# Hot-table hi/lo split: a second copy of the high part in PSUM for the subtract, with the PSUM banks regrouped into two three-bank tensors

A Trainium2 kernel in raw Bass, reviewed for correctness before it was run.

## The reference

~~~python
import numpy as np
import jax
import jax.numpy as jnp
def _softmax(x, axis=-1):
    return jax.nn.softmax(x, axis=axis)
def _gelu(x):
    return jax.nn.gelu(x, approximate=True)
def _silu(x):
    return jax.nn.silu(x)
def _sigmoid(x):
    return jax.nn.sigmoid(x)
def _layernorm(x, axis=-1, eps=1e-05):
    m = jnp.mean(x, axis=axis, keepdims=True)
    v = jnp.var(x, axis=axis, keepdims=True)
    return (x - m) / jnp.sqrt(v + eps)
def _scatter_add(tgt, idx, src, axis=0):
    return tgt.at[idx].add(src)
def _segment_sum(src, seg, n):
    return jax.ops.segment_sum(src, seg, n)
kernel_name = 'mk_dlrm_tower_d1_rec_r8_455df3'
def setup_inputs(seed: int=0):
    np.random.seed(seed)
    _w = jnp.asarray
    def _rec_inputs():
        import jax
        import jax.numpy as jnp
        _tk = jax.random.key(seed)
        dense_ctx = jax.random.normal(jax.random.fold_in(_tk, 190), (2048, 16), jnp.float32)
        ids = jnp.stack([jax.random.randint(jax.random.fold_in(_tk, 200 + f), (2048,), 0, v, jnp.int32) for f, v in enumerate([1000, 1250, 125000, 1250, 1250, 1000, 12500, 12500, 1000, 1250, 1250, 12500, 1000, 1250, 1000, 1000, 1250, 1000, 1250, 12500, 1250, 1000, 12500, 12500, 12500, 12500, 1250])], axis=1)
        tbl_0 = 0.05 * jax.random.normal(jax.random.fold_in(_tk, 500 + 0), (1000, 128), jnp.float32)
        tbl_1 = 0.05 * jax.random.normal(jax.random.fold_in(_tk, 500 + 1), (1250, 128), jnp.float32)
        tbl_2 = 0.05 * jax.random.normal(jax.random.fold_in(_tk, 500 + 2), (125000, 128), jnp.float32)
        tbl_3 = 0.05 * jax.random.normal(jax.random.fold_in(_tk, 500 + 3), (1250, 128), jnp.float32)
        tbl_4 = 0.05 * jax.random.normal(jax.random.fold_in(_tk, 500 + 4), (1250, 128), jnp.float32)
        tbl_5 = 0.05 * jax.random.normal(jax.random.fold_in(_tk, 500 + 5), (1000, 128), jnp.float32)
        tbl_6 = 0.05 * jax.random.normal(jax.random.fold_in(_tk, 500 + 6), (12500, 128), jnp.float32)
        tbl_7 = 0.05 * jax.random.normal(jax.random.fold_in(_tk, 500 + 7), (12500, 128), jnp.float32)
        tbl_8 = 0.05 * jax.random.normal(jax.random.fold_in(_tk, 500 + 8), (1000, 128), jnp.float32)
        tbl_9 = 0.05 * jax.random.normal(jax.random.fold_in(_tk, 500 + 9), (1250, 128), jnp.float32)
        tbl_10 = 0.05 * jax.random.normal(jax.random.fold_in(_tk, 500 + 10), (1250, 128), jnp.float32)
        tbl_11 = 0.05 * jax.random.normal(jax.random.fold_in(_tk, 500 + 11), (12500, 128), jnp.float32)
        tbl_12 = 0.05 * jax.random.normal(jax.random.fold_in(_tk, 500 + 12), (1000, 128), jnp.float32)
        tbl_13 = 0.05 * jax.random.normal(jax.random.fold_in(_tk, 500 + 13), (1250, 128), jnp.float32)
        tbl_14 = 0.05 * jax.random.normal(jax.random.fold_in(_tk, 500 + 14), (1000, 128), jnp.float32)
        tbl_15 = 0.05 * jax.random.normal(jax.random.fold_in(_tk, 500 + 15), (1000, 128), jnp.float32)
        tbl_16 = 0.05 * jax.random.normal(jax.random.fold_in(_tk, 500 + 16), (1250, 128), jnp.float32)
        tbl_17 = 0.05 * jax.random.normal(jax.random.fold_in(_tk, 500 + 17), (1000, 128), jnp.float32)
        tbl_18 = 0.05 * jax.random.normal(jax.random.fold_in(_tk, 500 + 18), (1250, 128), jnp.float32)
        tbl_19 = 0.05 * jax.random.normal(jax.random.fold_in(_tk, 500 + 19), (12500, 128), jnp.float32)
        tbl_20 = 0.05 * jax.random.normal(jax.random.fold_in(_tk, 500 + 20), (1250, 128), jnp.float32)
        tbl_21 = 0.05 * jax.random.normal(jax.random.fold_in(_tk, 500 + 21), (1000, 128), jnp.float32)
        tbl_22 = 0.05 * jax.random.normal(jax.random.fold_in(_tk, 500 + 22), (12500, 128), jnp.float32)
        tbl_23 = 0.05 * jax.random.normal(jax.random.fold_in(_tk, 500 + 23), (12500, 128), jnp.float32)
        tbl_24 = 0.05 * jax.random.normal(jax.random.fold_in(_tk, 500 + 24), (12500, 128), jnp.float32)
        tbl_25 = 0.05 * jax.random.normal(jax.random.fold_in(_tk, 500 + 25), (12500, 128), jnp.float32)
        tbl_26 = 0.05 * jax.random.normal(jax.random.fold_in(_tk, 500 + 26), (1250, 128), jnp.float32)
        _rk = jax.random.fold_in(_tk, 7)
        W_top1 = 0.0521996 * jax.random.normal(jax.random.fold_in(_tk, 801), (367, 512), jnp.float32)
        W_top2 = 0.0441942 * jax.random.normal(jax.random.fold_in(_tk, 802), (512, 256), jnp.float32)
        W_top3 = 0.0625 * jax.random.normal(jax.random.fold_in(_tk, 803), (256, 1), jnp.float32)
        b_top1 = jnp.zeros((512,), jnp.float32)
        b_top2 = jnp.zeros((256,), jnp.float32)
        return (dense_ctx, ids, tbl_0, tbl_1, tbl_2, tbl_3, tbl_4, tbl_5, tbl_6, tbl_7, tbl_8, tbl_9, tbl_10, tbl_11, tbl_12, tbl_13, tbl_14, tbl_15, tbl_16, tbl_17, tbl_18, tbl_19, tbl_20, tbl_21, tbl_22, tbl_23, tbl_24, tbl_25, tbl_26, W_top1, b_top1, W_top2, b_top2, W_top3)
    dense_ctx, ids, tbl_0, tbl_1, tbl_2, tbl_3, tbl_4, tbl_5, tbl_6, tbl_7, tbl_8, tbl_9, tbl_10, tbl_11, tbl_12, tbl_13, tbl_14, tbl_15, tbl_16, tbl_17, tbl_18, tbl_19, tbl_20, tbl_21, tbl_22, tbl_23, tbl_24, tbl_25, tbl_26, W_top1, b_top1, W_top2, b_top2, W_top3 = _rec_inputs()
    def _L0_rec_setup():
        import jax, jax.numpy as jnp
        import numpy as np
        def _tri_indices(num_feas):
            return np.array([i * num_feas + j for j in range(1, num_feas) for i in range(j)], dtype=np.int32)
        key = jax.random.key(seed)
        batch, num_feas, embed_dim = (2048, 27, 128)
        inputs = jax.random.normal(key, (batch, num_feas, embed_dim), dtype=jnp.float32)
        return {'inputs': inputs, 'num_feas': num_feas}
    _L0_rec_all = _L0_rec_setup()
    _L0_rec_in = {k: v for k, v in _L0_rec_all.items() if k in ()}
    del _L0_rec_all
    return {'dense_ctx': dense_ctx, 'ids': ids, 'tbl_0': tbl_0, 'tbl_1': tbl_1, 'tbl_2': tbl_2, 'tbl_3': tbl_3, 'tbl_4': tbl_4, 'tbl_5': tbl_5, 'tbl_6': tbl_6, 'tbl_7': tbl_7, 'tbl_8': tbl_8, 'tbl_9': tbl_9, 'tbl_10': tbl_10, 'tbl_11': tbl_11, 'tbl_12': tbl_12, 'tbl_13': tbl_13, 'tbl_14': tbl_14, 'tbl_15': tbl_15, 'tbl_16': tbl_16, 'tbl_17': tbl_17, 'tbl_18': tbl_18, 'tbl_19': tbl_19, 'tbl_20': tbl_20, 'tbl_21': tbl_21, 'tbl_22': tbl_22, 'tbl_23': tbl_23, 'tbl_24': tbl_24, 'tbl_25': tbl_25, 'tbl_26': tbl_26, 'W_top1': W_top1, 'b_top1': b_top1, 'W_top2': W_top2, 'b_top2': b_top2, 'W_top3': W_top3}
def reference(dense_ctx, ids, tbl_0, tbl_1, tbl_2, tbl_3, tbl_4, tbl_5, tbl_6, tbl_7, tbl_8, tbl_9, tbl_10, tbl_11, tbl_12, tbl_13, tbl_14, tbl_15, tbl_16, tbl_17, tbl_18, tbl_19, tbl_20, tbl_21, tbl_22, tbl_23, tbl_24, tbl_25, tbl_26, W_top1, b_top1, W_top2, b_top2, W_top3):
    import jax
    import jax.numpy as jnp
    def _L0_rec_ref(inputs, num_feas):
        import jax, jax.numpy as jnp
        import numpy as np
        def _tri_indices(num_feas):
            return np.array([i * num_feas + j for j in range(1, num_feas) for i in range(j)], dtype=np.int32)
        dot = jnp.einsum('bnd,bmd->bnm', inputs, inputs)
        idx = jnp.asarray(_tri_indices(num_feas))
        flat = dot.reshape(inputs.shape[0], num_feas * num_feas)
        return flat[:, idx]
    e = jnp.stack([tbl_0[ids[:, 0]], tbl_1[ids[:, 1]], tbl_2[ids[:, 2]], tbl_3[ids[:, 3]], tbl_4[ids[:, 4]], tbl_5[ids[:, 5]], tbl_6[ids[:, 6]], tbl_7[ids[:, 7]], tbl_8[ids[:, 8]], tbl_9[ids[:, 9]], tbl_10[ids[:, 10]], tbl_11[ids[:, 11]], tbl_12[ids[:, 12]], tbl_13[ids[:, 13]], tbl_14[ids[:, 14]], tbl_15[ids[:, 15]], tbl_16[ids[:, 16]], tbl_17[ids[:, 17]], tbl_18[ids[:, 18]], tbl_19[ids[:, 19]], tbl_20[ids[:, 20]], tbl_21[ids[:, 21]], tbl_22[ids[:, 22]], tbl_23[ids[:, 23]], tbl_24[ids[:, 24]], tbl_25[ids[:, 25]], tbl_26[ids[:, 26]]], axis=1)
    z = _L0_rec_ref(e, 27)
    z = z.reshape(z.shape[0], -1)
    h = jnp.concatenate([z, dense_ctx], axis=1)
    h = jnp.maximum(h @ W_top1 + b_top1, 0.0)
    h = jnp.maximum(h @ W_top2 + b_top2, 0.0)
    y = h @ W_top3
    return y
_drawn_inputs = setup_inputs
def setup_inputs(seed=0):
    import zlib
    import numpy as np
    out = dict(_drawn_inputs(seed))
    spreads = {'b_top1': (0.0, 0.1), 'b_top2': (0.0, 0.1)}
    factors = {}
    for name, (base, spread) in spreads.items():
        noise = np.random.default_rng([zlib.crc32(name.encode()), seed]).standard_normal(out[name].shape)
        drawn = base * np.exp(spread * noise) if base else spread * noise
        out[name] = jnp.asarray(drawn.astype(out[name].dtype))
    for name, factor in factors.items():
        out[name] = (out[name] * factor).astype(out[name].dtype)
    return out
~~~

## The kernel before

This version passed the check below.

~~~python
import concourse.bass as bass
from concourse import mybir
from contextlib import ExitStack
P = 128
BATCH = 2048
NF = 27
ST = 4
NS = BATCH // (ST * P)
TABLE_ROWS = [1000, 1250, 125000, 1250, 1250, 1000, 12500, 12500, 1000, 1250, 1250, 12500, 1000, 1250, 1000, 1000,
              1250, 1000, 1250, 12500, 1250, 1000, 12500, 12500, 12500, 12500, 1250]
HOT = [f for f in range(NF) if TABLE_ROWS[f] == 1000] + [26, 20]
HALF = 18
COLD = [f for f in range(NF) if f not in HOT and f != HALF] + [HALF]
SLOTS = COLD + HOT
NH, NC = len(HOT), len(COLD)
TABLES = HOT + [HALF]
NT = len(TABLES)
CR = 125
CHUNKS = [TABLE_ROWS[f] // CR for f in TABLES]
FROM = [sum(CHUNKS[:h]) for h in range(NT + 1)]
NCH = FROM[NH]
NX = CHUNKS[NH]
CH = max(CHUNKS)
KINDS = sorted(set(CHUNKS))
CR0 = 112
NDIST = (NF - 1) // 2
JC = 9
KC = NF // JC
KP = JC * NDIST
ND = 16
D0 = P - KP
D1 = ND - D0
KROWS = [P, KP + D1 + 1, KP]
H1, H2 = 512, 256
M1, M2 = H1 // P, H2 // P
SC = P // 2
WN = 2 * NF
SG = 32
BS = 8
NB_DOT = SG // BS
RP = NF - 1
SR = NF * RP + 1 + NDIST
TG = 4
NG = -(-NC // TG)
BACK = 3
NGX = (NC - 1) // TG
PART_ROWS = [TG * BACK, NC - 1 - TG * BACK]
ROWS_IN = [0, 1, 2, 0]
NI = 4
NO = 4
NB = 4
PLACE = [h % NB for h in range(NH)] + [3]
BEFORE = [max([g for g in range(h) if PLACE[g] == PLACE[h]], default=-1) for h in range(NT)]
LAG1 = 2
LAG2 = 3
STORED = 16 * (4 + 2)
assert ST == 4 and LAG1 < LAG2 < ST and NCH % NO == 0 and NH % 2 == 0 and NX == 10 and NGX == BACK + 1 == NG - 1
def pair_rows():
    rows = []
    for j in range(NF):
        for d in range(1, NDIST + 1):
            if j + d < NF:
                of = j, j + d
            elif j < NF - 1:
                of = j + 1, j + d - RP
            else:
                of = 0, NDIST + d
            a, b = SLOTS[of[0]], SLOTS[of[1]]
            hi, lo = max(a, b), min(a, b)
            rows.append(hi * (hi - 1) // 2 + lo)
    return rows
def dlrm_tower(nc, x):
    fp32, f32r, i32 = mybir.dt.float32, mybir.dt.float32r, mybir.dt.int32
    ALU = mybir.AluOpType
    ACT = mybir.ActivationFunctionType
    with ExitStack() as ctx:
        def sb(name, shape, dt=fp32):
            return ctx.enter_context(nc.sbuf_tensor(name, shape, dt))
        def ps(name, shape):
            return ctx.enter_context(nc.psum_tensor(name, shape, fp32))
        def sem(name):
            return ctx.enter_context(nc.semaphore(name))
        eT = sb("eT", [P, 2, P // 2, NF + NH, 2])
        table_hi = sb("table_hi", [CR, FROM[NT], P], f32r)
        table_lo = sb("table_lo", [CR, FROM[NT], P], f32r)
        rows = [sb(f"rows{i}", [P, NC, P]) for i in range(max(ROWS_IN) + 1)]
        hot_ids = [sb(f"hot_ids{i}", [P, ST * P], i32) for i in range(NI)]
        half_ids = sb("half_ids", [P, ST * P], i32)
        onehot = sb("onehot", [CR, NO, ST * P], f32r)
        row_number = sb("row_number", [P, len(KINDS), CH])
        cold_ids = sb("cold_ids", [P, NS * ST, NC], i32)
        ident = sb("ident", [P, P])
        dots = [sb(f"dots{i}", [P, WN, SG]) for i in range(2)]
        zT = [sb(f"zT{i}", [P, KC, P]) for i in range(2)]
        w1 = sb("w1", [P, KC, H1])
        w2 = sb("w2", [P, M1, H2])
        w3 = sb("w3", [P, M2])
        b2 = sb("b2", [P, M2])
        h1 = sb("h1", [P, M1, P])
        h2 = sb("h2", [P, M2, P])
        results = sb("results", [1, 2, P])
        y = [results[:, i, :] for i in range(2)]
        places = [dots[0][0:CR, :, :].rearrange("p i g -> p (i g)"), dots[1][0:CR, :, :].rearrange("p i g -> p (i g)"),
                  w2[0:CR, :, :].rearrange("p c n -> p (c n)"), w1[0:CR, :, :].rearrange("p c n -> p (c n)")]
        staging = [places[PLACE[h]][:, 0:CHUNKS[h] * P].rearrange("p (c d) -> p c d", d=P) for h in range(NT)]
        scratch = [nc.dram_tensor(f"dots_scratch{i}", (SR, P), fp32, kind="Internal").ap() for i in range(2)]
        ps_hot = [ps(f"ps_hot{i}", [P, ST * P]) for i in range(2)]
        ps_tr = [ps(f"ps_tr{i}", [P, TG, P]) for i in range(2)]
        ps_dot = [ps(f"ps_dot{i}", [P, ST * P]) for i in range(2)]
        ps_h1 = ps("ps_h1", [P, M1, P])
        ps_h2 = ps("ps_h2", [P, 4, P])
        last_h1 = [ps_hot[0][:, 0:P], ps_hot[1][:, 0:P], ps_tr[0][:, 0, :], ps_tr[1][:, 0, :]]
        last_h2 = [ps_dot[0][:, 0:P], ps_h1[:, 0, :]]
        banks = [ps_hot[0], ps_hot[1], ps_dot[0], ps_dot[1]]
        cold_ids_ready = [sem(f"cold_ids_ready{part}") for part in range(2)]
        hot_ids_ready = [sem(f"hot_ids_ready{i}") for i in range(NI)]
        raw_ready = [sem(f"raw_ready{h}") for h in range(NT)]
        first_ready = [sem(f"first_ready{part}") for part in range(2)]
        w1_ready = sem("w1_ready")
        w2_ready = sem("w2_ready")
        w3_ready = sem("w3_ready")
        b2_ready = sem("b2_ready")
        dense_ready = [sem(f"dense_ready{i}") for i in range(2)]
        row_number_ready = sem("row_number_ready")
        ident_zero = sem("ident_zero")
        ident_ready = sem("ident_ready")
        cleared = sem("cleared")
        hi_ready = sem("hi_ready")
        lo_ready = sem("lo_ready")
        onehot_ready = sem("onehot_ready")
        onehot_used = sem("onehot_used")
        half_ids_ready = sem("half_ids_ready")
        half_onehot_ready = sem("half_onehot_ready")
        half_onehot_used = sem("half_onehot_used")
        half_read = sem("half_read")
        hot_read = [sem(f"hot_read{i}") for i in range(2)]
        rows_ready = [[sem(f"rows_ready{t}_{part}") for part in range(2)] for t in range(ST)]
        transposed = [sem(f"transposed{t}") for t in range(ST)]
        tr_read = [sem(f"tr_read{i}") for i in range(2)]
        dot_done = sem("dot_done")
        dot_read = [sem(f"dot_read{i}") for i in range(2)]
        dots_stored = [sem(f"dots_stored{i}") for i in range(2)]
        z_ready = [sem(f"z_ready{i}") for i in range(2)]
        l1_done = sem("l1_done")
        h1_ready = sem("h1_ready")
        l2_done = sem("l2_done")
        h2_ready = sem("h2_ready")
        l3_done = sem("l3_done")
        l1_part_done = sem("l1_part_done")
        h1_part_ready = [sem(f"h1_part_ready{i}") for i in range(2)]
        l2_part_done = sem("l2_part_done")
        h2_part_ready = sem("h2_part_ready")
        y_ready = sem("y_ready")
        y_stored = [sem(f"y_stored{i}") for i in range(2)]
        z_last = [sem(f"z_last{c}") for c in range(KC)]
        sync_waited = sem("sync_waited")
        block = ctx.enter_context(nc.Block())
        def tile(n, t):
            return ST * n + t
        def uses(n, t):
            return (ST // 2) * n + t // 2
        def column0(t):
            return NH * (t // 2)
        def bank_reads(n, t, k):
            return 2 * tile(n, t) + k // 2
        def copy_products(copy, i, k):
            of = banks[k][:, 0:BS * WN].rearrange("p (g w) -> p w g", w=WN)
            return copy(dots[i][:, :, BS * k:BS * k + BS], of)
        def landed(n, part, final):
            return 16 * (PART_ROWS[part] * (n + 1) + (final and part == 1))
        def groups(final):
            return NG if final else NGX
        def tr_pair(t, g, final):
            return (groups(final) * t + g) % 2
        def bank_uses(n, t, g, final):
            return (NGX * ST // 2) * n + (groups(final) * t + g) // 2
        def banks_through(n, t, pair, final):
            return (NGX * ST // 2) * n + (groups(final) * (t + 1) + 1 - pair) // 2
        def hot_uses(n, h):
            return (NH // 2) * n + h // 2
        def ids_uses(n, h):
            return len(range(h % NI, NH, NI)) * n + h // NI
        def chunks(h):
            return range(FROM[h], FROM[h + 1])
        def parts(h):
            return 2 if h == 0 else 1
        def part_of(h, part):
            size = CHUNKS[h] // parts(h)
            return size * part, size * (part + 1)
        def splits(h, part=1):
            return part + 1 if h == 0 else h + 2
        def in_table(table, h, part):
            a, b = part_of(h, part)
            return table[:, FROM[h] + a:FROM[h] + b]
        def halves(n, c):
            return NX * (2 * n + c)
        def behind(n, t, lag):
            return (n, t - lag) if t >= lag else (n - 1, ST + t - lag)
        LAST = [(NS - 1, t) for t in range(ST)]
        def group(g):
            return range(TG * g, min(TG * g + TG, NC))
        def load_table(engine, h, part=0):
            a, b = part_of(h, part)
            of = x["hot"][h].rearrange("(p c) d -> p c d", p=CR)
            for at in (slice(0, CR0), slice(CR0, CR)):
                engine.dma_start(staging[h][at, a:b], of[at, a:b])\
                      .then_inc(raw_ready[h] if h else first_ready[part], 16)
        def store_dots(engine, i, groups):
            for s in groups:
                c, b = s // 2, s % 2
                at = SC * c + b
                to = scratch[i][1:1 + NF * RP, SG * s:SG * s + SG].rearrange("(j i) g -> j i g", i=RP)
                engine.dma_start(to, dots[i][at:at + WN - 1:2, NF * b + 1:NF * b + NF, :]).then_inc(dots_stored[i], 16)
        def store_first(engine, i, b):
            to = scratch[i][1 + NF * RP:SR, :].rearrange("i (c b g) -> c b i g", b=2, g=SG)[:, b]
            engine.dma_start(to, dots[i][b:b + SC + 1:SC, NF * b + NF - NDIST:NF * b + NF, :])\
                  .then_inc(dots_stored[i], 16)
        def load_pairs(engine, i, c, signal):
            pairs = bass.AP(scratch[i].tensor, (JC * c * (RP + 1) + 1) * P, [[(RP + 1) * P, JC], [P, NDIST], [1, P]])
            engine.dma_start(zT[i][0:KP, c, :], pairs).then_inc(signal, 16)
        @block.sync
        def _(sp):
            def wait(signal, count):
                sp.wait_ge(signal, count)
                sp.sem_inc(sync_waited, 1)
            def load_hot_ids(n, h):
                ids = x["hot_ids"][h:h + 1, bass.ds(n * (ST * P), ST * P)].rearrange("a s -> (a s)")
                sp.dma_start(hot_ids[h % NI][:, :], ids.partition_broadcast(P))\
                  .then_inc(hot_ids_ready[h % NI], 16)
            def load_half_ids(n):
                ids = x["hot_ids"][NH:NH + 1, bass.ds(n * (ST * P), ST * P)].rearrange("a s -> (a s)")
                sp.dma_start(half_ids[:, :], ids.partition_broadcast(P)).then_inc(half_ids_ready, 16)
            def load_weights():
                sp.wait_ge(lo_ready, splits(NH))
                at = 0
                for c in range(KC):
                    k = KROWS[c] - (c == 1)
                    sp.dma_start(w1[0:k, c, :], x["w1"][at:at + k, :]).then_inc(w1_ready, 16)
                    at += k
                bias_row = w1[KROWS[1] - 1:KROWS[1], 1, :]
                sp.dma_start(bias_row, x["b1"].rearrange("(a n) -> a n", a=1)).then_inc(w1_ready, 16)
                with nc.allow_non_contiguous_dma(reason="256 weights onto the partitions, once"):
                    sp.dma_start(w3[:, :], x["w3"].rearrange("(m p) o -> p (m o)", p=P)).then_inc(w3_ready, 16)
                    sp.dma_start(b2[:, :], x["b2"].rearrange("(m p) -> p m", p=P)).then_inc(b2_ready, 16)
                sp.dma_start(w2[:, :, :], x["w2"].rearrange("(c p) n -> p c n", p=P)).then_inc(w2_ready, 16)
                sp.wait_ge(cleared, 2)
            def supertile(n, first=False, final=False):
                for h in range(NI, NH):
                    if first:
                        sp.wait_ge(lo_ready, splits(BEFORE[h]))
                        load_table(sp, h)
                    wait(onehot_ready, NCH * n + FROM[h - NI + 1])
                    load_hot_ids(n, h)
                if first:
                    sp.wait_ge(lo_ready, splits(BEFORE[NH]))
                    load_table(sp, NH)
                    load_weights()
                if not final:
                    wait(onehot_ready, NCH * (n + 1))
                for t in range(ST):
                    i = t % 2
                    end = final and t == ST - 1
                    samples = bass.ds(tile(n, t) * P, P)
                    wait(z_ready[i], 16 * KC * uses(n, t))
                    wait(dot_read[0], 2 * tile(n, t) + 2)
                    wait(dot_read[1], 2 * tile(n, t) + 2)
                    store_dots(sp, i, range(2) if end else range(4))
                    for b in range(1 if end else 2):
                        store_first(sp, i, b)
                    if not (first and t == 0):
                        wait(l1_done, tile(n, t) - 1)
                    sp.dma_start(zT[i][KP:P, 0, :], x["dense"][0:D0, samples]).then_inc(dense_ready[i], 16)
                    sp.dma_start(zT[i][KP:KP + D1, 1, :], x["dense"][D0:ND, samples]).then_inc(dense_ready[i], 16)
                    if not final:
                        load_hot_ids(n + 1, t)
                    if not final and t == 2:
                        wait(half_onehot_ready, halves(n, 2))
                        load_half_ids(n + 1)
                    wait(dots_stored[i], STORED * (uses(n, t) + 1))
                    for c in range(KC):
                        if not end:
                            load_pairs(sp, i, c, z_ready[i])
                        elif c != 1:
                            load_pairs(sp, i, c, z_last[c])
            sp.dma_start(cold_ids[:, 0:ST, :], x["cold_ids"][:, 0:ST, :]).then_inc(cold_ids_ready[0], 16)
            load_hot_ids(0, 0)
            load_table(sp, 0, 1)
            load_hot_ids(0, 1)
            load_table(sp, 2)
            load_hot_ids(0, 2)
            load_hot_ids(0, 3)
            load_half_ids(0)
            sp.dma_start(cold_ids[:, ST:, :], x["cold_ids"][:, ST:, :]).then_inc(cold_ids_ready[1], 16)
            supertile(0, first=True)
            with sp.Fori(1, NS - 1) as n:
                supertile(n)
            supertile(NS - 1, final=True)
            for i in range(2):
                sp.wait_ge(y_stored[i], 16 * (ST // 2) * NS)
                sp.wait_ge(dots_stored[i], STORED * (ST // 2) * NS)
        @block.gpsimd
        def _(pool):
            pool.iota(row_number[:, 0, :], pattern=[[1, CH]], base=0, channel_multiplier=KINDS[0],
                      allow_small_or_imprecise_dtypes=True).then_inc(row_number_ready, 1)
            pool.iota(row_number[:, 1, :], pattern=[[1, CH]], base=0, channel_multiplier=KINDS[1],
                      allow_small_or_imprecise_dtypes=True).then_inc(row_number_ready, 1)
            pool.memset(ident[:, :], 0.0).then_inc(ident_zero, 1)
            pool.wait_ge(ident_zero, 1)
            pool.affine_select(out=ident[:, :], in_=ident[:, :], compare_op=ALU.not_equal, fill=1.0, base=0,
                               pattern=[[-1, P]], channel_multiplier=1).then_inc(ident_ready, 1)
            for k in range(NS * ST):
                n, t = k // ST, k % ST
                if k in (0, ST):
                    pool.wait_ge(cold_ids_ready[k // ST], 16)
                final = n == NS - 1
                n0, t0 = max([(m, u) for m in range(NS) for u in range(ST) if ROWS_IN[u] == ROWS_IN[t] and (m, u) < (n, t)],
                             default=(-1, 0))
                for f in range(NC if final else NC - 1):
                    g = f // TG
                    if f % TG == 0 and n0 >= 0 and g < groups(n0 == NS - 1):
                        pool.wait_ge(transposed[t0], NGX * n0 + g + 1)
                    pool.indirect_dma_start(
                        out=rows[ROWS_IN[t]][:, f, :], out_offset=None, in_=x["cold"][f][:, :],
                        in_offset=bass.IndirectOffsetOnAxis(ap=cold_ids[:, k, f:f + 1], axis=0),
                    ).then_inc(rows_ready[t][g // BACK], 16)
        @block.vector
        def _(dve):
            def split_low(h, part=0):
                a, b = part_of(h, part)
                dve.wait_ge(hi_ready, splits(h, part))
                dve.tensor_tensor(in_table(table_lo, h, part), staging[h][:, a:b], in_table(table_hi, h, part),
                                  ALU.subtract).then_inc(lo_ready, 1)
            def half_onehots(n, c, pairs):
                dve.wait_ge(half_ids_ready, 16 * (n + 1))
                for j in pairs:
                    if c == 0 and j < NO:
                        dve.wait_ge(onehot_used, NCH * n + NCH - NO + j + 1)
                    elif j >= NO:
                        dve.wait_ge(half_onehot_used, halves(n, c) + 2 * (j - NO + 1))
                    elif j == 0:
                        dve.wait_ge(half_onehot_used, halves(n, c))
                    for b in range(2):
                        k = 2 * j + b
                        row = row_number[0:CR, KINDS.index(CHUNKS[NH]), k:k + 1]
                        dve.tensor_scalar(onehot[:, j % NO, 2 * P * b:2 * P * b + 2 * P],
                                          half_ids[0:CR, 2 * P * c:2 * P * c + 2 * P], row, None, ALU.is_equal)\
                           .then_inc(half_onehot_ready, 1)
            def supertile(n, first=False, final=False):
                if not first:
                    dve.wait_ge(half_onehot_used, halves(n, 0))
                for h in range(NH):
                    if first:
                        split_low(h)
                    dve.wait_ge(hot_ids_ready[h % NI], 16 * (ids_uses(n, h) + 1))
                    for c in chunks(h):
                        if first and h == 0 and c == part_of(0, 1)[0]:
                            split_low(0, 1)
                        if not (first and c < NO):
                            dve.wait_ge(onehot_used, NCH * n + c - NO + 1)
                        k = c - FROM[h]
                        row = row_number[0:CR, KINDS.index(CHUNKS[h]), k:k + 1]
                        dve.tensor_scalar(onehot[:, c % NO, :], hot_ids[h % NI][0:CR, :], row, None,
                                          ALU.is_equal).then_inc(onehot_ready, 1)
                if first:
                    split_low(NH)
                if not final:
                    half_onehots(n, 0, range(NX // 2))
                for t in range(ST):
                    i = t % 2
                    for g in range(groups(final)):
                        if tr_pair(t, g, final) == 1:
                            f = group(g)
                            dve.wait_ge(transposed[t], NGX * n + g + 1)
                            if not (first and t == 0):
                                dve.wait_ge(dot_done, NB_DOT * (tile(n, t) - 1))
                            at = column0(t) + f[0]
                            dve.tensor_copy(eT[:, i, :, at:at + len(f), :],
                                            ps_tr[1][:, 0:len(f), :].rearrange("d f (q b) -> d q f b", b=2))\
                               .then_inc(tr_read[1], 1)
                    if not final and t == 1:
                        half_onehots(n, 1, range(NO))
                    dve.wait_ge(dots_stored[i], STORED * uses(n, t))
                    for k in (0, 2):
                        dve.wait_ge(dot_done, NB_DOT * tile(n, t) + k + 1)
                        copy_products(dve.tensor_copy, i, k).then_inc(dot_read[0], 1)
                    if not final and t == 1:
                        half_onehots(n, 1, range(NO, NX // 2))
            for i in range(2):
                dve.memset(zT[i][96:P, 1, :], 1.0).then_inc(cleared, 1)
            for i in range(2):
                dve.memset(ps_dot[i][:, :], 0.0).then_inc(cleared, 1)
            dve.wait_ge(row_number_ready, 2)
            supertile(0, first=True)
            with dve.Fori(1, NS - 1) as n:
                supertile(n)
            supertile(NS - 1, final=True)
            for m in range(2, M1):
                dve.wait_ge(l1_part_done, m + 1)
                dve.tensor_scalar(h1[:, m, :], last_h1[m], 0.0, None, ALU.max).then_inc(h1_part_ready[1], 1)
        @block.scalar
        def _(act):
            def split_high(h, part=0):
                a, b = part_of(h, part)
                act.wait_ge(raw_ready[h] if h else first_ready[part], 32)
                act.copy(in_table(table_hi, h, part), staging[h][:, a:b]).then_inc(hi_ready, 1)
            def half_out(n, c):
                act.wait_ge(half_onehot_used, halves(n, c) + NX)
                if c:
                    act.wait_ge(dot_done, NB_DOT * (tile(n, 1) + 1))
                at = column0(2 * c) + NC - 1
                act.copy(eT[:, :, :, at, :], ps_hot[0][:, 0:2 * P].rearrange("d (i q b) -> d i q b", i=2, b=2))\
                   .then_inc(half_read, 1)
            def hidden1(n, t):
                act.wait_ge(l1_done, tile(n, t) + 1)
                act.activation(h1[:, :, :], ps_h1[:, :, :], ACT.Relu).then_inc(h1_ready, 1)
            def hidden2(n, t):
                act.wait_ge(l2_done, tile(n, t) + 1)
                for m in range(M2):
                    act.activation(h2[:, m, :], ps_h2[:, m, :], ACT.Relu, bias=b2[:, m:m + 1]).then_inc(h2_ready, 1)
            def output(n, t, ending=False):
                act.wait_ge(l3_done, tile(n, t) + 1)
                if ending:
                    act.wait_ge(y_stored[t % 2], 16 * uses(n, t))
                elif not (isinstance(n, int) and tile(n, t) == 0):
                    before = behind(n, t, 1)
                    act.wait_ge(y_stored[before[1] % 2], 16 * (uses(*before) + 1))
                act.copy(y[t % 2], ps_h2[0:1, M2, :]).then_inc(y_ready, 1)
            def store_y(n, t):
                act.wait_ge(y_ready, tile(n, t) + 1)
                act.dma_start(x["y"][bass.ds(tile(n, t) * P, P), :].rearrange("s o -> o s"), y[t % 2])\
                   .then_inc(y_stored[t % 2], 16)
            def products_out(n, t):
                i = t % 2
                act.wait_ge(dots_stored[i], STORED * uses(n, t))
                for k in (1, 3):
                    act.wait_ge(dot_done, NB_DOT * tile(n, t) + k + 1)
                    copy_products(act.copy, i, k).then_inc(dot_read[1], 1)
            def transposed_out(n, t, g, first):
                f = group(g)
                act.wait_ge(transposed[t], NGX * n + g + 1)
                if not (first and t == 0):
                    act.wait_ge(dot_done, NB_DOT * (tile(n, t) - 1))
                at = column0(t) + f[0]
                act.copy(eT[:, t % 2, :, at:at + len(f), :],
                         ps_tr[0][:, 0:len(f), :].rearrange("d f (q b) -> d q f b", b=2)).then_inc(tr_read[0], 1)
            def supertile(n, first=False, final=False):
                if not first:
                    act.wait_ge(dot_done, NB_DOT * ST * n)
                for h in range(NH):
                    act.wait_ge(onehot_used, NCH * n + FROM[h + 1])
                    act.copy(eT[:, :, :, NC + h:NC + h + NH + 1:NH, :],
                             ps_hot[h % 2][:, :].rearrange("d (a i q b) -> d i q a b", a=2, i=2, b=2))\
                       .then_inc(hot_read[h % 2], 1)
                    if first and h + NB < NH:
                        split_high(h + NB)
                    if first and h == BEFORE[NH]:
                        split_high(NH)
                if not final:
                    half_out(n, 0)
                for t in range(ST):
                    end = final and t == ST - 1
                    own = [g for g in range(groups(final)) if tr_pair(t, g, final) == 0]
                    for g in own:
                        if not (end and g >= BACK):
                            transposed_out(n, t, g, first)
                    if first and t == LAG2:
                        act.wait_ge(b2_ready, 16)
                    if not (first and t < LAG2):
                        hidden2(*behind(n, t, LAG2))
                    if not (first and t < LAG1):
                        hidden1(*behind(n, t, LAG1))
                    for g in own:
                        if end and g >= BACK:
                            transposed_out(n, t, g, first)
                    if not (first and t < LAG2):
                        output(*behind(n, t, LAG2))
                    products_out(n, t)
                    if not final and t == 1:
                        half_out(n, 1)
                    if not (first and t < LAG2):
                        store_y(*behind(n, t, LAG2))
            load_table(act, 0, 0)
            load_table(act, 1)
            load_table(act, 3)
            split_high(0, 0)
            split_high(0, 1)
            for h in range(1, NB):
                split_high(h)
            supertile(0, first=True)
            with act.Fori(1, NS - 1) as n:
                supertile(n)
            supertile(NS - 1, final=True)
            act.wait_ge(dot_read[0], 2 * ST * NS)
            act.wait_ge(dot_read[1], 2 * ST * NS)
            act.wait_ge(z_ready[1], 16 * KC * uses(*LAST[ST - 1]))
            store_dots(act, 1, range(2, 4))
            store_first(act, 1, 1)
            hidden2(*LAST[1])
            hidden1(*LAST[2])
            output(*LAST[1])
            store_y(*LAST[1])
            act.wait_ge(dots_stored[1], STORED * (uses(*LAST[3]) + 1))
            load_pairs(act, 1, 1, z_last[1])
            hidden2(*LAST[2])
            output(*LAST[2], ending=True)
            store_y(*LAST[2])
            for m in range(2):
                act.wait_ge(l1_part_done, m + 1)
                act.activation(h1[:, m, :], last_h1[m], ACT.Relu).then_inc(h1_part_ready[0], 1)
            for m in range(M2):
                act.wait_ge(l2_part_done, m + 1)
                act.activation(h2[:, m, :], last_h2[m], ACT.Relu, bias=b2[:, m:m + 1]).then_inc(h2_part_ready, 1)
            output(*LAST[3], ending=True)
            store_y(*LAST[3])
        @block.tensor
        def _(pe):
            def lookups(n, first):
                for h in range(NH):
                    if first:
                        pe.wait_ge(lo_ready, splits(h, 0))
                    pe.wait_ge(hot_read[h % 2], hot_uses(n, h))
                    if h < 2 and not first:
                        pe.wait_ge(dot_read[h], bank_reads(n, 0, h) - 1)
                    for c in chunks(h):
                        if first and h == 0 and c == part_of(0, 1)[0]:
                            pe.wait_ge(lo_ready, splits(0, 1))
                        pe.wait_ge(onehot_ready, NCH * n + c + 1)
                        pe.matmul(ps_hot[h % 2][:, :], table_hi[:, c, :], onehot[:, c % NO, :],
                                  start=(c == FROM[h]), stop=False)
                        pe.matmul(ps_hot[h % 2][:, :], table_lo[:, c, :], onehot[:, c % NO, :],
                                  start=False, stop=(c == FROM[h + 1] - 1)).then_inc(onehot_used, 1)
            def half_lookup(n, c, first):
                if c == 0:
                    pe.wait_ge(hot_read[0], hot_uses(n, NH))
                    if first:
                        pe.wait_ge(lo_ready, splits(NH))
                else:
                    pe.wait_ge(dot_read[0], 2 * tile(n, 1) + 1)
                for k in range(NX):
                    j, b = k // 2, k % 2
                    pe.wait_ge(half_onehot_ready, halves(n, c) + k + 1)
                    of = onehot[:, j % NO, 2 * P * b:2 * P * b + 2 * P]
                    pe.matmul(ps_hot[0][:, 0:2 * P], table_hi[:, FROM[NH] + k, :], of, start=(k == 0), stop=False)
                    pe.matmul(ps_hot[0][:, 0:2 * P], table_lo[:, FROM[NH] + k, :], of, start=False, stop=(k == NX - 1))\
                      .then_inc(half_onehot_used, 1)
            def transposes(n, t, g, final):
                if g in (0, BACK):
                    part = g // BACK
                    pe.wait_ge(rows_ready[t][part], landed(n, part, final))
                pair = tr_pair(t, g, final)
                pe.wait_ge(tr_read[pair], bank_uses(n, t, g, final))
                for f in group(g):
                    last = pe.transpose(ps_tr[pair][:, f - TG * g, :], rows[ROWS_IN[t]][:, f, :], ident[:, :])
                last.then_inc(transposed[t], 1)
            def products(n, t, q, first, final):
                if q == 0:
                    for pair in range(2):
                        pe.wait_ge(tr_read[pair], banks_through(n, t, pair, final))
                        pe.wait_ge(hot_read[pair], hot_uses(n + 1, pair))
                    if not final:
                        pe.wait_ge(half_read, 2 * n + t // 2 + 1)
                if first and t == 0 and q == 1:
                    pe.wait_ge(cleared, 4)
                for k in (2 * q, 2 * q + 1):
                    if not (first and t == 0):
                        pe.wait_ge(dot_read[k % 2], bank_reads(n, t, k) - 1)
                    for g in range(BS):
                        for c in range(2):
                            e = eT[:, t % 2, SG * c + BS * k + g, column0(t):column0(t) + NF, :]
                            last = pe.matmul(banks[k][SC * c:SC * c + WN, WN * g:WN * g + WN],
                                             e.rearrange("d a b -> d (a b)"), e.rearrange("d a b -> d b a"),
                                             start=True, stop=True)
                    last.then_inc(dot_done, 1)
            def layer1(n, t, m):
                i = t % 2
                if m == 0:
                    pe.wait_ge(dense_ready[i], 32 * (uses(n, t) + 1))
                    pe.wait_ge(z_ready[i], 16 * KC * (uses(n, t) + 1))
                    pe.wait_ge(h1_ready, tile(n, t))
                for c in range(KC):
                    k = KROWS[c]
                    last = pe.matmul(ps_h1[:, m, :], w1[0:k, c, m * P:(m + 1) * P], zT[i][0:k, c, :],
                                     start=(c == 0), stop=(c == KC - 1))
                if m == M1 - 1:
                    last.then_inc(l1_done, 1)
            def last_layer1():
                pe.wait_ge(dense_ready[1], 32 * (uses(*LAST[3]) + 1))
                for c in range(KC):
                    pe.wait_ge(z_last[c], 16)
                    k = KROWS[c]
                    for m in range(M1):
                        of = pe.matmul(last_h1[m], w1[0:k, c, m * P:(m + 1) * P], zT[1][0:k, c, :],
                                       start=(c == 0), stop=(c == KC - 1))
                        if c == KC - 1:
                            of.then_inc(l1_part_done, 1)
            def layer2(n, t):
                pe.wait_ge(h1_ready, tile(n, t) + 1)
                pe.wait_ge(y_ready, tile(n, t))
                for m in range(M2):
                    for c in range(M1):
                        last = pe.matmul(ps_h2[:, m, :], w2[:, c, m * P:(m + 1) * P], h1[:, c, :],
                                         start=(c == 0), stop=(c == M1 - 1))
                last.then_inc(l2_done, 1)
            def last_layer2():
                for m in range(M2):
                    for at, c in enumerate((0, 2, 1, 3)):
                        if m == 0:
                            pe.wait_ge(h1_part_ready[c // 2], c % 2 + 1)
                        of = pe.matmul(last_h2[m], w2[:, c, m * P:(m + 1) * P], h1[:, c, :],
                                       start=(at == 0), stop=(at == M1 - 1))
                    of.then_inc(l2_part_done, 1)
            def layer3(n, t, parts=False):
                if not parts:
                    pe.wait_ge(h2_ready, M2 * (tile(n, t) + 1))
                else:
                    pe.wait_ge(y_ready, tile(n, t))
                for m in range(M2):
                    if parts:
                        pe.wait_ge(h2_part_ready, m + 1)
                    last = pe.matmul(ps_h2[0:1, M2, :], w3[:, m:m + 1], h2[:, m, :],
                                     start=(m == 0), stop=(m == M2 - 1))
                last.then_inc(l3_done, 1)
            def supertile(n, first=False, final=False):
                lookups(n, first)
                if not final:
                    half_lookup(n, 0, first)
                for t in range(ST):
                    end = final and t == ST - 1
                    for g in range(groups(final)):
                        if end and g == BACK:
                            for m in range(BACK - 1, M1):
                                layer1(*behind(n, t, LAG1), m)
                            layer2(*behind(n, t, LAG2))
                        elif g and not (first and t <= LAG1 or end and g > BACK):
                            layer1(*behind(n, t, LAG1), g - 1)
                        transposes(n, t, g, final)
                    if not final and not (first and t <= LAG1):
                        layer1(*behind(n, t, LAG1), M1 - 1)
                    if not (first and t < LAG2 or end):
                        layer2(*behind(n, t, LAG2))
                    if end:
                        layer3(*behind(n, t, LAG2))
                    products(n, t, 0, first, final)
                    if first and t == LAG1:
                        pe.wait_ge(w1_ready, 16 * (KC + 1))
                        pe.wait_ge(w2_ready, 16)
                        pe.wait_ge(w3_ready, 16)
                        for m in range(M1):
                            layer1(n, 0, m)
                    if not (first and t < LAG2 or end):
                        layer3(*behind(n, t, LAG2))
                    products(n, t, 1, first, final)
                    if not final and t == 1:
                        half_lookup(n, 1, first)
            pe.wait_ge(ident_ready, 1)
            supertile(0, first=True)
            for n in range(1, NS - 1):
                supertile(n)
            supertile(NS - 1, final=True)
            layer2(*LAST[1])
            for m in range(M1):
                layer1(*LAST[2], m)
            layer3(*LAST[1])
            layer2(*LAST[2])
            layer3(*LAST[2])
            last_layer1()
            last_layer2()
            layer3(*LAST[3], parts=True)
def kernel(**inputs):
    import numpy as np
    import concourse.bacc as bacc
    from concourse.bass_utils import run_bass_kernel_spmd
    nc = bacc.Bacc("TRN2", target_bir_lowering=False, num_devices=1)
    ids = np.asarray(inputs["ids"]).reshape(NS * ST, 2, 2, SG, NF).transpose(0, 1, 3, 2, 4).reshape(BATCH, NF)
    w1 = np.ascontiguousarray(inputs["W_top1"])
    npairs = NF * NDIST
    order = pair_rows()
    w1_rows = (order[0:KP] + list(range(npairs, npairs + D0)) + order[KP:2 * KP]
               + list(range(npairs + D0, npairs + ND)) + order[2 * KP:])
    arrays = {
        "cold_ids": np.ascontiguousarray(ids[:, COLD].reshape(NS * ST, P, NC).transpose(1, 0, 2)),
        "hot_ids": np.ascontiguousarray(ids[:, TABLES].T),
        "dense": np.ascontiguousarray(np.asarray(inputs["dense_ctx"]).T),
        "w1": np.ascontiguousarray(w1[w1_rows]),
        "b1": np.ascontiguousarray(inputs["b_top1"]),
        "w2": np.ascontiguousarray(inputs["W_top2"]),
        "b2": np.ascontiguousarray(inputs["b_top2"]),
        "w3": np.ascontiguousarray(inputs["W_top3"]),
    }
    for f in range(NF):
        arrays[f"tbl_{f}"] = np.ascontiguousarray(inputs[f"tbl_{f}"])
    x = {name: nc.dram_tensor(f"in_{name}", a.shape, mybir.dt.from_np(a.dtype), kind="ExternalInput").ap()
         for name, a in arrays.items()}
    x["cold"] = [x[f"tbl_{f}"] for f in COLD]
    x["hot"] = [x[f"tbl_{f}"] for f in TABLES]
    x["y"] = nc.dram_tensor("out_y", (BATCH, 1), mybir.dt.float32, kind="ExternalOutput").ap()
    dlrm_tower(nc, x)
    r = run_bass_kernel_spmd(nc, [{f"in_{name}": a for name, a in arrays.items()}], core_ids=[0])
    return r.results[0]["out_y"]
~~~

## The change

At start-up the resident tables are split into a rounded high part and a low remainder, so that the one-hot lookups can run as float32r matmuls. The change has ScalarE write the rounded high part twice, once into `table_hi` and once into PSUM banks that are idle until the first transposes. VectorE then subtracts with one SBUF input and one PSUM input instead of two SBUF inputs. To give each copy a contiguous region, the transpose and layer-1 banks become `ps_tr_h1` and the product and layer-2 banks become `ps_dot_h2`. Even and odd tables alternate between the two regions.

~~~diff
--- before.py
+++ after.py
@@ -104,12 +104,15 @@
                   w2[0:CR, :, :].rearrange("p c n -> p (c n)"), w1[0:CR, :, :].rearrange("p c n -> p (c n)")]
         staging = [places[PLACE[h]][:, 0:CHUNKS[h] * P].rearrange("p (c d) -> p c d", d=P) for h in range(NT)]
         scratch = [nc.dram_tensor(f"dots_scratch{i}", (SR, P), fp32, kind="Internal").ap() for i in range(2)]
         ps_hot = [ps(f"ps_hot{i}", [P, ST * P]) for i in range(2)]
-        ps_tr = [ps(f"ps_tr{i}", [P, TG, P]) for i in range(2)]
-        ps_dot = [ps(f"ps_dot{i}", [P, ST * P]) for i in range(2)]
-        ps_h1 = ps("ps_h1", [P, M1, P])
-        ps_h2 = ps("ps_h2", [P, 4, P])
+        ps_tr_h1 = ps("ps_tr_h1", [P, 3, 4, P])
+        ps_dot_h2 = ps("ps_dot_h2", [P, 3, 4, P])
+        apart = [bank.rearrange("p a c d -> p (a c) d")[0:CR] for bank in (ps_tr_h1, ps_dot_h2)]
+        ps_tr = [ps_tr_h1[:, i] for i in range(2)]
+        ps_dot = [ps_dot_h2[:, i].rearrange("p c d -> p (c d)") for i in range(2)]
+        ps_h1 = ps_tr_h1[:, 2]
+        ps_h2 = ps_dot_h2[:, 2]
         last_h1 = [ps_hot[0][:, 0:P], ps_hot[1][:, 0:P], ps_tr[0][:, 0, :], ps_tr[1][:, 0, :]]
         last_h2 = [ps_dot[0][:, 0:P], ps_h1[:, 0, :]]
         banks = [ps_hot[0], ps_hot[1], ps_dot[0], ps_dot[1]]
         cold_ids_ready = [sem(f"cold_ids_ready{part}") for part in range(2)]
@@ -327,9 +330,10 @@
         def _(dve):
             def split_low(h, part=0):
                 a, b = part_of(h, part)
                 dve.wait_ge(hi_ready, splits(h, part))
-                dve.tensor_tensor(in_table(table_lo, h, part), staging[h][:, a:b], in_table(table_hi, h, part),
+                high = apart[h % 2][:, 0:CHUNKS[h]] if h else in_table(table_hi, h, part)
+                dve.tensor_tensor(in_table(table_lo, h, part), staging[h][:, a:b], high,
                                   ALU.subtract).then_inc(lo_ready, 1)
             def half_onehots(n, c, pairs):
                 dve.wait_ge(half_ids_ready, 16 * (n + 1))
                 for j in pairs:
@@ -401,9 +405,14 @@
         def _(act):
             def split_high(h, part=0):
                 a, b = part_of(h, part)
                 act.wait_ge(raw_ready[h] if h else first_ready[part], 32)
-                act.copy(in_table(table_hi, h, part), staging[h][:, a:b]).then_inc(hi_ready, 1)
+                high = act.copy(in_table(table_hi, h, part), staging[h][:, a:b])
+                if h:
+                    if h > 2:
+                        act.wait_ge(lo_ready, splits(h - 2))
+                    high = act.copy(apart[h % 2][:, 0:CHUNKS[h]].bitcast(f32r), staging[h])
+                high.then_inc(hi_ready, 1)
             def half_out(n, c):
                 act.wait_ge(half_onehot_used, halves(n, c) + NX)
                 if c:
                     act.wait_ge(dot_done, NB_DOT * (tile(n, 1) + 1))
~~~

## The check

The check is the build for the chip, then a run in the instruction-level simulator with its race detector on. The run must end, and the outputs must be finite and agree with the reference within bounds. The ways it can end:

A. it passes
B. a data race: two accesses to the same memory (SBUF, PSUM or DRAM) that nothing orders, a PSUM bank conflict among them
C. a semaphore race: a wait that different increments can meet, or an increment or clear that is not ordered with a wait and can change what the wait sees
D. deadlock or hang: instructions wait on each other for ever, whether the build finds the cycle, the simulator stops, or the run times out
E. NaN or inf turns up in an output or on the way
F. wrong values: finite, but they differ from the reference by more than the check allows
G. a read of memory that was never written or still holds another tile's data, or an access out of bounds
H. the build refuses the kernel: no space, an operand or instruction that the hardware rules do not allow, or a check of the builder such as low-precision accumulation
I. the chip stops the program with an error

## The review, before the run

**Shapes and space.** `NH` is 10, `NT` is 11, and `CHUNKS` is eight 8s and three 10s. `ps_hot` takes 2 banks and each new tensor takes 3 x 512 fp32, or 3 banks, so the total is 8. Each view (`ps_tr`, `ps_dot`, `ps_h1`, `ps_h2`) still starts on a bank and keeps its old shape, so every matmul output stays in one bank. `apart[...]` is [125, 12, 128] and at most 10 chunks are used.

**Operand rules.** The subtract has one PSUM input, which VectorE allows. Both PSUM accesses are 4-byte. The ScalarE write is rounded to float32r exactly as `table_hi` is, so `table_lo` keeps its value. The direct `rearrange` on the tensor handle, the `bitcast`, and a ScalarE write over two or three banks are small build risks.

**Semaphore counts.** `hi_ready` still rises once per split, 12 in all. For `h > 0` the increment sits on the second copy. The `table_hi` copy ahead of it is on the same in-order engine, so PE's wait on `lo_ready` still covers it. `lo_ready` ends at 12 and only VectorE raises it.

**Deadlock.** `act.wait_ge(lo_ready, splits(h - 2))` is new.
- `split_high(3)` needs 3, which is `split_low(1)`. That runs after table 0's one-hots, whose last one needs `onehot_used` 4. PE reaches that with table 0 alone.
- `split_high(4)` follows ScalarE's evacuation for h=0 and needs `split_low(2)`, behind table 1's one-hots. PE uses `ps_hot[1]` there and needs nothing further from ScalarE.
- In general `split_high(h+4)` needs `split_low(h+2)`, behind the lookups of table h+1, which need the evacuation of h-1. That is already done.
- `split_high(10)` follows h=7 and needs `lo_ready` 10, which is `split_low(8)`. No cycle.

**Reuse within `apart`.** Table h overwrites the region of h-2 only after `split_low(h-2)`. Tables h and h-1 are in different tensors, so ScalarE and VectorE do not meet in a bank there.

**Hand-over to PE.** `half_lookup(0, 0, first)` waits `lo_ready >= splits(NH)`, which is 12, before the first transpose. Every later use of `ps_tr`, `ps_h1`, `ps_dot` and `ps_h2` follows that. Table values left in rows 54–63 of the product banks are finite, and `store_dots` never selects those rows.

**First use of `apart`.** This place deserves the least trust. `apart[1]` starts at `ps_dot_h2` bank 0, so for h=1 its 8 chunks cover 1024 columns, exactly `ps_dot[0]` and `ps_dot[1]`, on partitions 0–124. VectorE still opens with `dve.memset(ps_dot[i][:, :], 0.0).then_inc(cleared, 1)` over the same two banks.

ScalarE's path to the h=1 write is its own loads, then `split_high(0, 0)` and `split_high(0, 1)` on `first_ready`, then `raw_ready[1] >= 32`. All of those are raised by table DMAs issued from ScalarE or SP, and none of the SP ones waits for VectorE. The new `lo_ready` wait is skipped, because `if h > 2` is false.

`cleared` is waited on only by SP (`sp.wait_ge(cleared, 2)`) and by PE in `products` (`pe.wait_ge(cleared, 4)`). ScalarE never waits on it. The memset and the ScalarE copy are therefore two unordered writes from two engines to the same banks and quadrants.

In the old layout the memset had only PE and later readers to order against, and `cleared` did that. Now the memset will usually finish long before the DMA lands, so values would probably be right. Time is not an ordering, though, and on the chip an overlap is a PSUM bank collision by the Trainium skill's PSUM page. h=3 and later odd tables are ordered through `lo_ready`. `apart[0]` has no start-up memset, so h=2 is clean.

A ScalarE wait for `cleared >= 4` before the h=1 PSUM copy would close it.

Chances: A 0.10, B 0.79, C 0.01, D 0.02, E 0.01, F 0.01, G 0.01, H 0.04, I 0.01.

Forecast: B

## The result

The version failed with a data race.

~~~text
PsumBankConflict: PSUM bank conflict (core 0): Activation WRITE(ps_dot_h2) and the earlier DVE WRITE(ps_dot_h2) both use PSUM bank 5, partitions 0-31, and nothing orders them: the earlier instruction is DVE instruction #3 and engine Activation is only synchronized with DVE instructions through #0. Two engines may not access one 2048-byte PSUM bank within the same 32-partition quadrant at the same time, reads included and whether or not their bytes overlap (here partitions 0-127 on DVE and 0-124 on Activation): the bank is one single-ported RAM per partition and the hardware does not arbitrate. On trn2 the NEFF runs to completion and NRT reports TRAINIUM_NC_ERROR_TYPE_PSUM_COLLISION (NRT_EXEC_COMPLETED_WITH_ERR, code 1004), a colliding read can return corrupted data and a colliding Activation or DVE write is mostly dropped; measured for every pairing of a PE write, an Activation read or write and a DVE read or write in one block, clean across quadrants and across banks. Order the two with a semaphore wait, or put them on different banks. (neuron-cc's scheduler fences such pairs, in a pass concourse does not run; Tile serializes the accesses to each PSUM bank.)
Prior Instruction I-1408 : DVE Memset out=[dt.float32@ps_dot_h2_set:[[1536, 128], [1, 512]]] mode=Const constant=0  update:S[cleared]++1
Current Instruction I-2442 : ACT TensorCopy out=[dt.float32r@ps_dot_h2_set:[[1536, 125], [1, 1024]]] in=[dt.float32@dots1_set:[[1728, 125], [1, 1024]]]  update:S[hi_ready]++1
~~~

## The repair

A later version passed the same check. Against the failing version:

~~~diff
--- before.py
+++ after.py
@@ -167,8 +167,8 @@
         def bank_reads(n, t, k):
             return 2 * tile(n, t) + k // 2
         def copy_products(copy, i, k):
-            of = banks[k][:, 0:BS * WN].rearrange("p (g w) -> p w g", w=WN)
-            return copy(dots[i][:, :, BS * k:BS * k + BS], of)
+            of = banks[k][0:SC + WN, 0:BS * WN].rearrange("p (g w) -> p w g", w=WN)
+            return copy(dots[i][0:SC + WN, :, BS * k:BS * k + BS], of)
         def landed(n, part, final):
             return 16 * (PART_ROWS[part] * (n + 1) + (final and part == 1))
         def groups(final):
@@ -391,8 +391,6 @@
                         half_onehots(n, 1, range(NO, NX // 2))
             for i in range(2):
                 dve.memset(zT[i][96:P, 1, :], 1.0).then_inc(cleared, 1)
-            for i in range(2):
-                dve.memset(ps_dot[i][:, :], 0.0).then_inc(cleared, 1)
             dve.wait_ge(row_number_ready, 2)
             supertile(0, first=True)
             with dve.Fori(1, NS - 1) as n:
@@ -568,8 +566,6 @@
                         pe.wait_ge(hot_read[pair], hot_uses(n + 1, pair))
                     if not final:
                         pe.wait_ge(half_read, 2 * n + t // 2 + 1)
-                if first and t == 0 and q == 1:
-                    pe.wait_ge(cleared, 4)
                 for k in (2 * q, 2 * q + 1):
                     if not (first and t == 0):
                         pe.wait_ge(dot_read[k % 2], bank_reads(n, t, k) - 1)
~~~

## Which parts matter

Each of these was run through the same check:

- only the part of the repair at lines 170 to 171 (from `of = banks[k][:, 0:BS * WN].rearrange("p (g w) -> p w g", w=WN)`) of the failing version: failed with a data race, as before
- only the part of the repair at lines 394 to 395 (from `for i in range(2):`) of the failing version: deadlocked ("DeadlockException: Deadlock detected! / simulate(): machine quiescent with 42 timeline(s) still parked — deadlock: /   core 0 I-116: parked on SemWait { wait: SyncWait { sync_type: semaphore, id: 154, ant_name: Some("dot_read0"), wait_mode: sem_ge_imm, wait_value: Some(2), wait_reg: None }, receive_overhead_ns: 0 }")
- only the part of the repair at lines 571 to 572 (from `if first and t == 0 and q == 1:`) of the failing version: failed with a data race, as before
- the repair without its part at lines 170 to 171 (from `of = banks[k][:, 0:BS * WN].rearrange("p (g w) -> p w g", w=WN)`) of the failing version: read memory that it had not written, or went out of bounds ("RuntimeError: Attempt to read data for psum tensor ps_dot_h2 (id: 4) accessed memory that's partially uninitialized")
- the repair without its part at lines 394 to 395 (from `for i in range(2):`) of the failing version: failed with a data race, as before
- the repair without its part at lines 571 to 572 (from `if first and t == 0 and q == 1:`) of the failing version: deadlocked ("DeadlockException: Deadlock detected! / simulate(): machine quiescent with 42 timeline(s) still parked — deadlock: /   core 0 I-116: parked on SemWait { wait: SyncWait { sync_type: semaphore, id: 154, ant_name: Some("dot_read0"), wait_mode: sem_ge_imm, wait_value: Some(2), wait_reg: None }, receive_overhead_ns: 0 }")

## Why

**The fault.** VectorE opens with four memsets. Two write `zT`, and the next two are `dve.memset(ps_dot[i][:, :], 0.0).then_inc(cleared, 1)`. Before the change nothing else touched the `ps_dot` banks until PE had passed `pe.wait_ge(cleared, 4)`. Their evacuations wait on `dot_done`, so that one wait ordered everything.

The change gives those banks an earlier writer. `apart[1]` starts at the first bank of `ps_dot_h2`. For h=1 the new `act.copy(apart[h % 2][:, 0:CHUNKS[h]].bitcast(f32r), staging[h])` writes 8 × 128 = 1024 columns, which is `ps_dot[0]` and `ps_dot[1]`, on partitions 0–124.

Before that write ScalarE has waited only for `first_ready[0]`, `first_ready[1]` and `raw_ready[1]`. Table DMAs raise all three, and none of those DMAs waits for VectorE. The new `act.wait_ge(lo_ready, splits(h - 2))` sits under `if h > 2`, so h=1 skips it.

**The message.** `ps_hot` takes banks 0–1, `ps_tr_h1` 2–4 and `ps_dot_h2` 5–7, so bank 5 is `ps_dot[0]`. The third memset in VectorE's code order writes it, which fits "DVE instruction #3". The source is `dots1` with 1024 columns. That fits h=1 and h=5, which both stage in `dots[1]`, but h=5 comes after a `lo_ready` wait. "Only synchronized with DVE instructions through #0" therefore points to h=1.

**The repair.** Deleting the two `ps_dot` memsets removes one side of the conflict. Every partial repair that kept them failed with the race as before. The other two parts do nothing against the race, but the deletion makes both necessary.

- *The PE wait.* Without the memsets `cleared` stops at 2. PE stands at `pe.wait_ge(cleared, 4)`, in `products` with q=1 of the first tile, ahead of the matmuls into `banks[2]` and `banks[3]`, which are `ps_dot[0]` and `ps_dot[1]`. VectorE's copy for k=2 waits for the third `dot_done`, so `dot_read[0]` stays at 1. SP stands at `wait(dot_read[0], 2 * tile(n, t) + 2)`, which is 2 for the first tile. That agrees with the parked `dot_read0` wait of 2. Both runs that removed the memsets and kept this wait deadlocked.
- *The narrower copy.* Products write rows 0–53 and 64–117 (`SC` = 64, `WN` = 54). `copy_products` read all 128 rows, and the memsets had filled the rest. After the deletion the table copies still fill the gap up to row 124, but nothing writes rows 125–127 before the first of these reads. The run without this part failed on partially uninitialized `ps_dot_h2`. Reading `0:SC + WN`, rows 0–117, stays inside written memory. Rows 54–63 then hold old table values, and `store_dots` and `store_first` never select them.

This is a cure, not a silencing. The unordered write is gone, and the zeros it supplied never reached a stored product.

A smaller repair keeps the memsets and adds `act.wait_ge(cleared, 4)` before the PSUM copy for h=1. VectorE raises `cleared` before any wait of its own, so this should add no cycle (not run).

The evidence does not show how close in time the memset and the copy come.

## On a chip

Yes, if the two overlap: the Trainium skill's PSUM page reports that ScalarE and VectorE writes to one bank and quadrant raise `PSUM_COLLISION` (status 1004), with the colliding write mostly dropped, which would spoil the high part that `table_lo` is computed from. Nothing in the code keeps them apart, but nothing shown says whether the memset and the later copy would overlap in a real run.

## The review in hindsight

The review named the cause and the right letter. The deciding step was to list what ScalarE had waited for before its first write to the regrouped banks, and to see that "The new `lo_ready` wait is skipped, because `if h > 2` is false." It then searched for every wait on `cleared` and found only SP and PE. It also sized the h=1 write at 1024 columns, exactly the two memset banks.

The suggested ScalarE wait on `cleared` differs from the repair that passed and was not run. The deadlock and region-reuse arguments agree with the repaired version, which kept the new `lo_ready` waits and passed.

## What to carry to other kernels

When idle PSUM banks are lent to a new use at start-up, list every instruction that already touches them, initial memsets included, and check that waits order the new writer with each. Look hardest at the first use of each region, because a reuse wait guarded by a condition such as `h > 2` orders nothing there. Before deleting an initialising memset, find the waits that count its increment and the reads that rely on its bytes: here the deletion alone deadlocked, and with the wait removed but the wide read kept, it read unwritten PSUM.
